# A change to a kernel

A Trainium2 kernel in raw Bass. Each change is traced through the code before it is run; then its result is given, and at the end why.

## The inputs

From the reference program:

~~~python
kernel_name = 'mk_decoder_postln_d1_seqx_r4_54f300'
~~~

The reference program's inputs, by name, type and shape:

~~~text
x: float32 [1, 2048, 256]
ctx_1024: float32 [1, 1601, 256]
L0_attn_wq: float32 [256, 256]
L0_attn_bq: float32 [256]
L0_attn_wk: float32 [256, 256]
L0_attn_bk: float32 [256]
L0_attn_wv: float32 [256, 256]
L0_attn_bv: float32 [256]
L0_attn_wo: float32 [256, 256]
L0_attn_bo: float32 [256]
L0_xattn_learnable_matrix: float32 [256, 256]
L0_ffn_shared_w1: float32 [1024, 256]
L0_ffn_shared_w2: float32 [256, 1024]
L0_ffn_experts_w1: float32 [8, 1024, 256]
L0_ffn_experts_w2: float32 [8, 256, 1024]
L0_ffn_gate_w: float32 [8, 256]
~~~

## The kernel

This version passes the check below. Parts that the changes do not touch are left out, as marked.

~~~python
import numpy as np
import concourse.bass as bass
from concourse import mybir
from contextlib import ExitStack
S = 2048
D = 256
H = 16
DH = D // H
CTX = 1601
HID = 1024
NE = 8
P = 128
DC = D // P
NT = S // P
QB = 512
NQ = S // QB
TPQ = QB // P
HC = HID // P
CT = (CTX + P - 1) // P
CLAST = CTX - (CT - 1) * P
EPS = 1e-5
NEG = -1.0e30
WSCALE = 256.0
SLOTS = 4
MROW = 96
ZROW = SLOTS * DH
NSTACK = 4
QUADS = [(qb, 4 * k) for qb in range(NQ) for k in range(qb + 1)]
NQUAD = len(QUADS)
PIECES = [(t, c, min(QB, (t + 1) * P - c)) for t in range(NT) for c in range(0, (t + 1) * P, QB)]
NPIECE = len(PIECES)
PIECES_OF_QUAD = [5, 5, 5, 5, 4, 4, 4, 4, 4, 0]
assert sum(PIECES_OF_QUAD) == NPIECE and len(PIECES_OF_QUAD) == NQUAD
VW = 32
def decoder_layer(nc, x, xT, ctx_n, ctxT, wq, wk, wv, wo, b_qk, bv, bo, lm, w1T, w2T, gT, out):
    f32, f16, bf16, u32 = mybir.dt.float32, mybir.dt.float16, mybir.dt.bfloat16, mybir.dt.uint32
    ALU = mybir.AluOpType
    ACT = mybir.ActivationFunctionType
    X = mybir.AxisListType.X
    q_split = nc.dram_tensor("q_split", (2, D, S), f16).ap()
    k_split = nc.dram_tensor("k_split", (2, D, S), f16).ap()
    whole = ExitStack()
    with whole:
        def keep(name, shape, dt):
            return whole.enter_context(nc.sbuf_tensor(name, shape, dt))
# ... lines 46 to 52 left out
        attn = keep("attn", [P, NT, DH + D], f32)
        with ExitStack() as two:
            values = two.enter_context(nc.sbuf_tensor("values", [P, H, NT, VW], f32))
            qstack = two.enter_context(nc.sbuf_tensor("qstack", [P, NSTACK, S], f16))
            kstack = two.enter_context(nc.sbuf_tensor("kstack", [P, NSTACK, S], f16))
            project(nc, f32, f16, ALU, ACT, x, xT, ctx_n, ctxT, wq, wk, wv, wo, b_qk, bv, bo, lm, gT,
                    q_split, k_split, res, wo_split, xm, gate_split, bo_rows, ident32, eps_col,
                    attn, values, qstack, kstack)
            attend(nc, f32, f16, bf16, ALU, ACT, X, q_split, k_split, ident32, attn, values, qstack, kstack)
        with ExitStack() as three:
            x2T = three.enter_context(nc.sbuf_tensor("x2T", [P, 2, DC, S], f16))
            gates = three.enter_context(nc.sbuf_tensor("gates", [P, NT, NE + 1], f32))
            mix(nc, f32, f16, u32, ALU, ACT, res, attn, wo_split, xm, gate_split, bo_rows, ident32,
                eps_col, x2T, gates)
            feed_forward(nc, f32, f16, ALU, ACT, res, x2T, gates, eps_col, w1T, w2T, out)
def project(nc, f32, f16, ALU, ACT, x, xT, ctx_n, ctxT, wq, wk, wv, wo, b_qk, bv, bo, lm, gT,
            q_split, k_split, res, wo_split, xm, gate_split, bo_rows, ident32, eps_col,
            attn, values, qstack, kstack):
    es = ExitStack()
    with es:
        def sb(name, shape, dt):
            return es.enter_context(nc.sbuf_tensor(name, shape, dt))
        def sem(name):
            return es.enter_context(nc.semaphore(name))
# ... lines 77 to 90 left out
        proj = [es.enter_context(nc.psum_tensor(f"proj{i}", [P, QB], f32)) for i in range(2)]
        vps = [es.enter_context(nc.psum_tensor(f"vps{i}", [P, D], f32)) for i in range(2)]
        tps = [es.enter_context(nc.psum_tensor(f"tps{i}", [P, D], f32)) for i in range(2)]
        mps = es.enter_context(nc.psum_tensor("mps", [P, DC, D], f32))
# ... lines 95 to 104 left out
        def _(sp):
            for c in range(DC):
                sp.dma_start(xT_sb[:, c, :], xT[c * P:(c + 1) * P, :]).then_inc(xT_in, 16)
            for n, w in enumerate((wq, wk, wv, wo)):
                sp.dma_start(w_in[:, n], w.rearrange("(c p) n -> p c n", p=P)).then_inc(w_loaded, 16)
            sp.dma_start(res[:], x.rearrange("(t p) d -> p t d", p=P)).then_inc(res_in, 16)
            for q in range(NQ):
                for n in range(4):
                    sp.wait_ge(qk_lo, 4 * q + n + 1)
                    what, c = n // 2, n % 2
                    for half in range(2):
                        sp.dma_start((q_split, k_split)[what][half, c * P:(c + 1) * P, q * QB:(q + 1) * QB],
                                     qk16[:, n, half, :]).then_inc(qk_stored[n], 16)
            sp.wait_ge(res_in, 16)
            for n in range(4):
                sp.wait_ge(qk_stored[n], 16 * 2 * NQ)
        @block.scalar
        def _(act):
            nc.scalar.dma_start(b_cols[:], b_qk).then_inc(small_in, 16)
            nc.scalar.dma_start(g_in[:], gT.rearrange("(c p) n -> p c n", p=P)).then_inc(small_in, 16)
            nc.scalar.dma_start(bo_rows[:], bo.partition_broadcast(P)).then_inc(small_in, 16)
            nc.scalar.dma_start(bv_rows[:], bv.partition_broadcast(P)).then_inc(small_in, 16)
            for c in range(DC):
                nc.scalar.dma_start(ctxT_sb[:, c, :], ctxT[c * P:(c + 1) * P, :]).then_inc(ctx_in, 16)
            nc.scalar.dma_start(lm_sb[:], lm.rearrange("(c p) n -> p c n", p=P)).then_inc(ctx_in, 16)
            nc.scalar.dma_start(ctx_sb[:, 0:CT - 1, :], ctx_n[0:(CT - 1) * P, :].rearrange("(t p) d -> p t d", p=P)).then_inc(ctx_in, 16)
            nc.scalar.dma_start(ctx_sb[0:CLAST, CT - 1, :], ctx_n[(CT - 1) * P:CTX, :]).then_inc(ctx_in, 16)
            act.wait_ge(small_in, 16 * 4)
            nc.scalar.activation(bq_scaled[:], b_cols[:, 0], ACT.Copy, scale=0.25).then_inc(bias_scaled, 1)
            act.wait_ge(bias_scaled, 1)
            for g in range(4 * NQ):
                what, c = (g % 4) // 2, g % 2
                act.wait_ge(qk_ready, g + 1)
                if g >= 2:
                    act.wait_ge(qk_lo, g - 1)
                nc.scalar.activation(qk32[:, g % 2], proj[g % 2][:], ACT.Identity,
                                     bias=bq_scaled[:, c:c + 1] if what == 0 else b_cols[:, 1, c:c + 1],
                                     scale=DH ** -0.5 if what == 0 else 1.0).then_inc(qk_copied, 1)
            for t in range(CT):
                n = P if t < CT - 1 else CLAST
                act.wait_ge(t_ready, t + 1)
                nc.scalar.activation(t_act[0:n, t], tps[t % 2][0:n], ACT.Gelu).then_inc(t_done, 1)
        @block.gpsimd
        def _(pool):
            nc.gpsimd.memset(ident32[:], 0.0).then_inc(pool_zeroed, 1)
            nc.gpsimd.memset(eps_col[:], EPS).then_inc(pool_done, 1)
            nc.gpsimd.memset(values[:, :, :, DH:VW], 0.0).then_inc(pool_zeroed, 1)
            pool.wait_ge(pool_zeroed, 2)
            nc.gpsimd.affine_select(out=ident32[:], in_=ident32[:], compare_op=ALU.not_equal, fill=1.0,
                                    base=0, pattern=[[-1, P]], channel_multiplier=1).then_inc(pool_done, 1)
            nc.gpsimd.memset(values[:, :, :, DH:DH + 1], 1.0).then_inc(pool_done, 1)
            pool.wait_ge(pool_done, 3)
        @block.vector
        def _(dve):
            def split(hi, lo, whole_, n):
                nc.vector.tensor_copy(hi, whole_).then_inc(hi_done, 1)
                dve.wait_ge(hi_done, n)
                nc.vector.tensor_tensor(lo, whole_, hi, ALU.subtract).then_inc(split_done, 1)
            nc.vector.memset(kstack[ZROW:P], 0.0).then_inc(stacks_set, 1)
            nc.vector.memset(qstack[ZROW:P], 0.0).then_inc(stacks_set, 1)
            dve.wait_ge(stacks_set, 1)
            nc.vector.memset(kstack[MROW:MROW + 1], 1.0).then_inc(stacks_set, 1)
            dve.wait_ge(w_loaded, 16 * 4)
            for n in range(2):
                split(w_split[:, n, 0], w_split[:, n, 1], w_in[:, n], n + 1)
            dve.wait_ge(xT_in, 16 * DC)
            for q in range(NQ):
                cols = slice(q * QB, (q + 1) * QB)
                split(x_split[:, 0, :, cols], x_split[:, 1, :, cols], xT_sb[:, :, cols], 3 + q)
            split(w_split[:, 2, 0], w_split[:, 2, 1], w_in[:, 2], 3 + NQ)
            split(wo_split[:, 0], wo_split[:, 1], w_in[:, 3], 4 + NQ)
            dve.wait_ge(small_in, 16 * 4)
            split(gate_split[:, 0], gate_split[:, 1], g_in[:], 5 + NQ)
            for g in range(4 * NQ):
                dve.wait_ge(qk_copied, g + 1)
                if g >= 4:
                    dve.wait_ge(qk_stored[g % 4], 32 * (g // 4))
                nc.vector.tensor_copy(qk16[:, g % 4, 0], qk32[:, g % 2]).then_inc(qk_hi, 1)
                dve.wait_ge(qk_hi, g + 1)
                nc.vector.tensor_tensor(qk16[:, g % 4, 1], qk32[:, g % 2], qk16[:, g % 4, 0],
                                        ALU.subtract).then_inc(qk_lo, 1)
            for t in range(NT):
                dve.wait_ge(v_ready, t + 1)
                nc.vector.tensor_tensor(values[:, :, t, 0:DH], vps[t % 2][:].rearrange("p (h d) -> p h d", d=DH),
                                        bv_rows[:].rearrange("p (h d) -> p h d", d=DH), ALU.add).then_inc(v_done, 1)
            dve.wait_ge(m_ready, 1)
            nc.vector.tensor_copy(xm[:], mps[:]).then_inc(m_copied, 1)
        @block.tensor
        def _(pe):
            products = [(0, 0), (0, 1), (1, 0)]
            for g in range(4 * NQ):
                q, what, c = g // 4, (g % 4) // 2, g % 2
                pe.wait_ge(split_done, 3 + q)
                if g >= 2:
                    pe.wait_ge(qk_copied, g - 1)
                n = 0
                for k in range(DC):
                    for a, b in products:
                        mm = nc.tensor.matmul(proj[g % 2][:], w_split[:, what, a, k, c * P:(c + 1) * P],
                                              x_split[:, b, k, q * QB:(q + 1) * QB], start=(n == 0), stop=(n == 5))
                        n += 1
                mm.then_inc(qk_ready, 1)
            pe.wait_ge(split_done, 3 + NQ)
            for t in range(NT):
                if t >= 2:
                    pe.wait_ge(v_done, t - 1)
                n = 0
                for k in range(DC):
                    for a, b in products:
                        mm = nc.tensor.matmul(vps[t % 2][:], x_split[:, a, k, t * P:(t + 1) * P],
                                              w_split[:, 2, b, k], start=(n == 0), stop=(n == 5))
                        n += 1
                mm.then_inc(v_ready, 1)
            pe.wait_ge(ctx_in, 16 * 5)
            for t in range(CT):
                n = P if t < CT - 1 else CLAST
                if t >= 2:
                    pe.wait_ge(t_done, t - 1)
                for k in range(DC):
                    mm = nc.tensor.matmul(tps[t % 2][0:n], ctxT_sb[:, k, t * P:t * P + n], lm_sb[:, k],
                                          start=(k == 0), stop=(k == DC - 1))
                mm.then_inc(t_ready, 1)
            for c in range(DC):
                for t in range(CT):
                    n = P if t < CT - 1 else CLAST
                    pe.wait_ge(t_done, t + 1)
                    mm = nc.tensor.matmul(mps[:, c], t_act[0:n, t, c * P:(c + 1) * P], ctx_sb[0:n, t],
                                          start=(t == 0), stop=(t == CT - 1))
            mm.then_inc(m_ready, 1)
def attend(nc, f32, f16, bf16, ALU, ACT, X, q_split, k_split, ident32, attn, values, qstack, kstack):
    es = ExitStack()
    with es:
        def sb(name, shape, dt):
            return es.enter_context(nc.sbuf_tensor(name, shape, dt))
        def sem(name):
            return es.enter_context(nc.semaphore(name))
        ident16 = sb("ident16", [P, P], bf16)
        hide_keys = sb("hide_keys", [P, P], bf16)
        hide_queries = sb("hide_queries", [P, P], bf16)
        zeros16 = sb("zeros16", [P, P], bf16)
        ones16 = sb("ones16", [P, QB], bf16)
        fold = sb("fold", [P, VW], f32)
        probs = sb("probs", [P, 2, TPQ * QB], f32)
# ... lines 248 to 253 left out
        scores = [es.enter_context(nc.psum_tensor(f"scores{i}", [P, 2 * QB], f32)) for i in range(2)]
        piece = [es.enter_context(nc.psum_tensor(f"piece{i}", [P, QB], f32)) for i in range(2)]
        acc = es.enter_context(nc.psum_tensor("acc", [P, QB], f32))
        misc = es.enter_context(nc.psum_tensor("misc", [P, QB], f32))
        folded = misc[:, 0:TPQ * VW].rearrange("p (t v) -> p t v", v=VW)
        maxT = misc[0:NT, 256:256 + P]
        const_zero, const_done = sem("const_zero"), sem("const_done")
        stack_in = [sem(f"stack_in{n}") for n in range(NSTACK)]
# ... lines 262 to 264 left out
        max_found, maxT_ready, max_row_ready = sem("max_found"), sem("maxT_ready"), sem("max_row_ready")
        v_ready, pv_done, acc_copied = sem("v_ready"), sem("pv_done"), sem("acc_copied")
        folded_ready, inv_ready, normed = sem("folded_ready"), sem("inv_ready"), sem("normed")
        half_width = []
        for qb, k0 in QUADS:
# ... lines 270 to 273 left out
        def _(sp):
            def load_stack(h, slot):
                for s in range(SLOTS):
                    for dst, src, half in ((qstack, q_split, s // 2), (kstack, k_split, s % 2)):
                        sp.dma_start(dst[s * DH:(s + 1) * DH, slot, :],
                                     src[half, bass.ds(h * DH, DH), :]).then_inc(stack_in[slot], 16)
            def load_max(slot, n):
                sp.wait_ge(max_row_ready, n)
                sp.dma_start(qstack[MROW:MROW + 1, slot, :], max_row[:, :]).then_inc(max_in, 16)
            for h in range(NSTACK):
                load_stack(h, h)
            load_max(0, 1)
            def turn(i, last):
                for j in range(NSTACK):
                    if not (last and j == NSTACK - 1):
                        load_max((j + 1) % NSTACK, i + j + 2)
                    if not last:
                        sp.wait_ge(scores_ready, i * (2 * NQUAD) + 2 * NQUAD * (j + 1))
                        load_stack(i + (j + NSTACK), j)
            with sp.Fori(0, H // NSTACK - 1) as k:
                turn(k * NSTACK, False)
            turn(H - NSTACK, True)
        @block.gpsimd
        def _(pool):
            nc.gpsimd.memset(ident16[:], 0.0).then_inc(const_zero, 1)
            nc.gpsimd.memset(hide_keys[:], 0.0).then_inc(const_zero, 1)
            nc.gpsimd.memset(hide_queries[:], 0.0).then_inc(const_zero, 1)
            nc.gpsimd.memset(zeros16[:], 0.0).then_inc(const_done, 1)
            nc.gpsimd.memset(ones16[:], 1.0).then_inc(const_done, 1)
            nc.gpsimd.memset(fold[:], 0.0).then_inc(const_zero, 1)
            nc.gpsimd.memset(v_head[:, 1], 1.0).then_inc(const_done, 1)
            nc.gpsimd.memset(partial[:], NEG * 10.0).then_inc(const_done, 1)
            pool.wait_ge(const_zero, 4)
            nc.gpsimd.affine_select(out=ident16[:], in_=ident16[:], compare_op=ALU.not_equal, fill=1.0,
                                    base=0, pattern=[[-1, P]], channel_multiplier=1).then_inc(const_done, 1)
            nc.gpsimd.affine_select(out=hide_keys[:], in_=hide_keys[:], compare_op=ALU.is_ge, fill=NEG,
                                    base=0, pattern=[[-1, P]], channel_multiplier=1).then_inc(const_done, 1)
            nc.gpsimd.affine_select(out=hide_queries[:], in_=hide_queries[:], compare_op=ALU.is_ge, fill=NEG,
                                    base=0, pattern=[[1, P]], channel_multiplier=-1).then_inc(const_done, 1)
            for r in range(P // VW):
                pool.wait_ge(const_zero, 4 + r)
                nc.gpsimd.affine_select(out=fold[:], in_=fold[:], compare_op=ALU.not_equal, fill=1.0,
                                        base=-VW * r, pattern=[[-1, VW]], channel_multiplier=1).then_inc(const_zero, 1)
            pool.wait_ge(const_zero, 4 + P // VW)
            def copy_values(h, n, slot, first):
                if not first:
                    pool.wait_ge(pv_done, n * NQUAD - NQUAD + 1)
                nc.gpsimd.tensor_copy(v_head[:, slot], values[:, bass.ds(h, 1)].rearrange("p o t v -> p (o t) v")).then_inc(v_ready, 1)
            copy_values(0, 0, 0, True)
            copy_values(1, 1, 1, False)
            with pool.Fori(1, H // 2) as k:
                for j in range(2):
                    copy_values(k * 2 + j, k * 2 + j, j, False)
        @block.scalar
        def _(act):
            act.wait_ge(const_done, 7)
            for half in range(2):
                for j in range(2):
                    at = (2 * half + j) * QB
                    fill = nc.scalar.activation(probs[:, 1, at:at + QB], ones16[:], ACT.Copy)
                fill.then_inc(exp_done, 1)
            def head(h, last):
                for s, (qb, k0) in enumerate(QUADS):
                    for half in range(2):
                        w = sum(half_width[s][half])
                        act.wait_ge(scores_ready, h * (2 * NQUAD) + (2 * s + half + 1))
                        if half == 0:
                            act.wait_ge(pv_done, h * NQUAD + s)
                        nc.scalar.activation(probs[:, s % 2, half * 2 * QB:half * 2 * QB + w],
                                             scores[half][:, 0:w], ACT.Exp).then_inc(exp_done, 1)
                    for b in range(NQ):
                        if b < NQ - 1 and s == LAST_QUAD[b] + 1:
                            act.wait_ge(pv_done, h * NQUAD + LAST_QUAD[b] + 2)
                            act.wait_ge(folded_ready, h * NQ + b)
                            nc.scalar.activation(acc_sb[:, b % 2], acc[:], ACT.Copy).then_inc(acc_copied, 1)
                    if s == 0:
                        act.wait_ge(pv_done, h * NQUAD + 1)
                        act.wait_ge(folded_ready, h * NQ)
                        nc.scalar.activation(acc_sb[:, (NQ - 1) % 2], acc[:], ACT.Copy).then_inc(acc_copied, 1)
            with act.Fori(0, H) as h:
                head(h, False)
            act.wait_ge(pv_done, H * NQUAD + 1)
            act.wait_ge(folded_ready, H * NQ)
            nc.scalar.activation(acc_sb[:, (NQ - 1) % 2], acc[:], ACT.Copy).then_inc(acc_copied, 1)
        @block.tensor
        def _(pe):
            pe.wait_ge(const_done, 7)
            pe.wait_ge(const_zero, 4 + P // VW)
            def form_piece(h, slot, n):
                t, c, w = PIECES[n]
                bank = piece[n % 2]
                if not (isinstance(h, int) and h == 0 and n < 2):
                    pe.wait_ge(piece_done, h * NPIECE + (n - 1))
                diagonal = c + w == (t + 1) * P
                mm = nc.tensor.matmul(bank[:, 0:w], qstack[0:MROW, slot, t * P:(t + 1) * P],
                                      kstack[0:MROW, slot, c:c + w], start=True, stop=not diagonal)
                if diagonal:
                    mm = nc.tensor.matmul(bank[:, w - P:w], ident16[:], hide_keys[:], start=False, stop=True)
                mm.then_inc(piece_ready, 1)
            pe.wait_ge(stack_in[0], STACK_DMAS)
            for n in range(NPIECE):
                form_piece(0, 0, n)
            pe.wait_ge(max_found, 1)
            nc.tensor.transpose(maxT, neg_max[:], ident32[:]).then_inc(maxT_ready, 1)
            def scores_half(h, slot, s, half):
                qb, k0 = QUADS[s]
                pe.wait_ge(exp_done, h * (2 * NQUAD) + (2 * s + half + 1))
                at = 0
                for j in (2 * half, 2 * half + 1):
                    w = half_width[s][half][j % 2]
                    kt = k0 + j
                    diagonal = k0 == qb * TPQ
                    mm = nc.tensor.matmul(scores[half][:, at:at + w], kstack[0:MROW + 1, slot, kt * P:(kt + 1) * P],
                                          qstack[0:MROW + 1, slot, (qb + 1) * QB - w:(qb + 1) * QB],
                                          start=True, stop=not diagonal)
                    if diagonal:
                        mm = nc.tensor.matmul(scores[half][:, at:at + P], ident16[:], hide_queries[:],
                                              start=False, stop=True)
                    at += w
                mm.then_inc(scores_ready, 1)
            def weigh(h, slot, s, exps):
                qb, k0 = QUADS[s]
                pe.wait_ge(exp_done, exps)
                first, last = k0 == 0, s == LAST_QUAD[qb]
                if first:
                    pe.wait_ge(acc_copied, h * NQ + (qb + 1))
                    pe.wait_ge(v_ready, h + 1)
                if qb == 0:
                    nc.tensor.matmul(acc[:], zeros16[:], ones16[:], start=True, stop=False)
                for j in range(TPQ):
                    w = half_width[s][j // 2][j % 2]
                    at = j // 2 * 2 * QB + (0 if j % 2 == 0 else half_width[s][j // 2][0])
                    mm = nc.tensor.matmul(acc[VW * j:VW * (j + 1), QB - w:QB], v_head[:, slot, k0 + j],
                                          probs[:, s % 2, at:at + w], start=first and qb > 0, stop=last)
                mm.then_inc(pv_done, 1)
            def fold_block(n, qb):
                pe.wait_ge(acc_copied, n)
                pe.wait_ge(normed, n - 1)
                for t in range(TPQ):
                    mm = nc.tensor.matmul(folded[:, t], acc_sb[:, qb % 2, t * P:(t + 1) * P], fold[:],
                                          start=True, stop=True)
                mm.then_inc(folded_ready, 1)
            nc.tensor.matmul(acc[:], zeros16[:], ones16[:], start=True, stop=False)
            def head(i, j, last):
                h = i + j
                slot, next_slot = j, (j + 1) % NSTACK
                piece_n = 0
                pe.wait_ge(max_in, h * 16 + 16)
                if not last:
                    pe.wait_ge(stack_in[next_slot], (i // NSTACK + 1 + (j + 1) // NSTACK) * STACK_DMAS
                               if isinstance(i, int) else i * (STACK_DMAS // NSTACK) + (1 + (j + 1) // NSTACK) * STACK_DMAS)
                for s in range(NQUAD):
                    todo = 0 if last else PIECES_OF_QUAD[s]
                    def some(m):
                        nonlocal piece_n, todo
                        for _ in range(min(m, todo)):
                            form_piece(h + 1, next_slot, piece_n)
                            piece_n += 1
                            todo -= 1
                    scores_half(h, slot, s, 0)
                    some(2)
                    scores_half(h, slot, s, 1)
                    some(2)
                    if s == NQUAD - 1 and not last:
                        pe.wait_ge(max_found, h + 2)
                        pe.wait_ge(normed, h * NQ + NQ)
                        nc.tensor.transpose(maxT, neg_max[:], ident32[:]).then_inc(maxT_ready, 1)
                    if s == 0:
                        weigh(None, (j + 1) % 2, NQUAD - 1, h * (2 * NQUAD) + 2)
                    else:
                        weigh(h, j % 2, s - 1, h * (2 * NQUAD) + (2 * s + 2))
                    some(5)
                    if s == 1:
                        fold_block(h * NQ + 1, NQ - 1)
                    for b in range(NQ - 1):
                        if s == LAST_QUAD[b] + 2:
                            fold_block(h * NQ + (b + 2), b)
            turns(pe, head)
            weigh(None, (H - 1) % 2, NQUAD - 1, H * 2 * NQUAD + 2)
            fold_block(H * NQ + 1, NQ - 1)
        @block.vector
        def _(dve):
            dve.wait_ge(const_done, 7)
            def reduce_piece(h, n):
                t, c, w = PIECES[n]
                dve.wait_ge(piece_ready, h * NPIECE + (n + 1))
                nc.vector.tensor_reduce(out=partial[:, t, c // QB:c // QB + 1], in_=piece[n % 2][:, 0:w],
                                        axis=X, op=ALU.max).then_inc(piece_done, 1)
            def find_max(h):
                dve.wait_ge(piece_done, h * NPIECE + NPIECE)
                nc.vector.tensor_reduce(out=neg_max[:], in_=partial[:], axis=X, op=ALU.max, negate=True).then_inc(max_found, 1)
            def copy_max(h, first):
                dve.wait_ge(maxT_ready, h + 1)
                if not first:
                    dve.wait_ge(max_in, h * 16)
                nc.vector.tensor_copy(max_row[:], maxT).then_inc(max_row_ready, 1)
            def norm_block(h, n, qb, pad):
                dve.wait_ge(folded_ready, n)
                nc.vector.reciprocal(inv[:], folded[:, :, DH:DH + 1]).then_inc(inv_ready, 1)
                dve.wait_ge(inv_ready, n)
                nc.vector.tensor_tensor(attn[:, qb * TPQ:(qb + 1) * TPQ, bass.ds(h * DH + pad * DH, DH)],
                                        folded[:, :, 0:DH], inv[:].broadcast_to([P, TPQ, DH]), ALU.mult).then_inc(normed, 1)
            for n in range(NPIECE):
                reduce_piece(0, n)
            find_max(0)
            copy_max(0, True)
            def head(i, j, last):
                h = i + j
                piece_n = 0
                for s in range(NQUAD):
                    if not last:
                        for _ in range(PIECES_OF_QUAD[s]):
                            reduce_piece(h + 1, piece_n)
                            piece_n += 1
                    if s == NQUAD - 2 and not last:
                        find_max(h + 1)
                    for b in range(NQ - 1):
                        if s == LAST_QUAD[b] + 2:
                            norm_block(h, h * NQ + (b + 2), b, 1)
                    if s == 1:
                        norm_block(h, h * NQ + 1, NQ - 1, 0)
                    if s == NQUAD - 1 and not last:
                        copy_max(h + 1, False)
            turns(dve, head)
            norm_block(H, H * NQ + 1, NQ - 1, 0)
LAST_QUAD = [max(s for s, (b, _) in enumerate(QUADS) if b == qb) for qb in range(NQ)]
STACK_DMAS = 16 * 2 * SLOTS
def turns(engine, head):
    with engine.Fori(0, H // NSTACK - 1) as k:
        for j in range(NSTACK):
            head(k * NSTACK, j, False)
    for j in range(NSTACK):
        head(H - NSTACK, j, j == NSTACK - 1)
def mix(nc, f32, f16, u32, ALU, ACT, res, attn, wo_split, xm, gate_split, bo_rows, ident32,
        eps_col, x2T, gates):
    es = ExitStack()
    with es:
        def sb(name, shape, dt):
            return es.enter_context(nc.sbuf_tensor(name, shape, dt))
        def sem(name):
            return es.enter_context(nc.semaphore(name))
        yT = sb("yT", [P, 2, 2, DC, QB], f16)
        yT32 = sb("yT32", [P, 2, DC, QB], f32)
        summed = sb("summed", [P, 2, TPQ, D], f32)
        stats = sb("stats", [P, 2, TPQ, 6], f32)
        mean_var = sb("mean_var", [P, 2, TPQ, 2], f32)
        sd = sb("sd", [P, 2, TPQ], f32)
# ... lines 521 to 531 left out
        tps = [es.enter_context(nc.psum_tensor(f"turned{i}", [P, DC, QB], f32)) for i in range(2)]
        ops = [es.enter_context(nc.psum_tensor(f"ops{i}", [P, TPQ, D], f32)) for i in range(2)]
# ... lines 534 to 537 left out
        NI = 3 * NQ
        NM = 2 * NQ
        block = es.enter_context(nc.Block())
        def halves(n):
            if n < NM:
                return yT[:, n % 2]
            g = n - NM
            return x2T[:, :, :, g * QB:(g + 1) * QB]
        def los(n):
            return n + 1 if n < NQ else n + 1 - NQ
        @block.tensor
        def _(pe):
            def wait_read(n):
                pe.wait_ge(hi_done, n + 1)
                if n // NQ != 1:
                    pe.wait_ge(lo_done, los(n))
            def turn(n):
                step, g = divmod(n, NQ)
                if n >= 2:
                    wait_read(n - 2)
                if step:
                    pe.wait_ge(ln_done, (n - NQ + 1))
                for c in range(DC):
                    for t in range(TPQ):
                        tile = g * TPQ + t
                        src = attn[:, tile, DH + c * P:DH + (c + 1) * P] if step == 0 else res[:, tile, c * P:(c + 1) * P]
                        mm = nc.tensor.transpose(tps[n % 2][:, c, t * P:(t + 1) * P], src, ident32[:])
                mm.then_inc(turned, 1)
            def multiply(n):
                step = n // NQ
                w = (wo_split, xm, gate_split)[step]
                width = D if step < 2 else NE
                wait_read(n)
                if n >= 2:
                    pe.wait_ge(added, n - 1)
                for t in range(TPQ):
                    if step == 1:
                        for k in range(DC):
                            mm = nc.tensor.matmul(ops[n % 2][:, t], yT32[:, n % 2, k, t * P:(t + 1) * P], w[:, k],
                                                  start=(k == 0), stop=(k == DC - 1))
                        continue
                    m = 0
                    for k in range(DC):
                        for a, b in ((0, 0), (0, 1), (1, 0)):
                            mm = nc.tensor.matmul(ops[n % 2][:, t, 0:width], halves(n)[:, a, k, t * P:(t + 1) * P],
                                                  w[:, b, k], start=(m == 0), stop=(m == 5))
                            m += 1
                mm.then_inc(product, 1)
            turn(0)
            for n in range(NI):
                if n + 1 < NI:
                    turn(n + 1)
                multiply(n)
        @block.scalar
        def _(act):
            def hi(n):
                act.wait_ge(turned, n + 1)
                if 2 <= n < NM:
                    act.wait_ge(product, n - 1)
                nc.scalar.activation(yT32[:, n % 2] if n // NQ == 1 else halves(n)[:, 0], tps[n % 2][:],
                                     ACT.Copy).then_inc(hi_done, 1)
            hi(0)
            for n in range(NI):
                if n + 1 < NI:
                    hi(n + 1)
                if n < NM:
                    act.wait_ge(aggr_done, TPQ * (n + 1))
                    if n >= 2:
                        act.wait_ge(rstd_done, n - 1)
                    nc.scalar.activation(sd[:, n % 2], mean_var[:, n % 2, :, 1], ACT.Sqrt, bias=eps_col[:]).then_inc(sd_done, 1)
            act.wait_ge(vstep, 1)
            nc.scalar.activation(gap_exp[:], gap[:], ACT.Exp).then_inc(exp_done, 1)
        @block.gpsimd
        def _(pool):
            for g in range(NQ):
                nc.gpsimd.tensor_tensor(res[:, g * TPQ:(g + 1) * TPQ], res[:, g * TPQ:(g + 1) * TPQ],
                                        bo_rows[:].rearrange("p (o d) -> p o d", o=1).broadcast_to([P, TPQ, D]), ALU.add).then_inc(biased, 1)
            nc.gpsimd.iota(experts[:], pattern=[[0, 1], [1, NE]], base=0, channel_multiplier=0,
                           allow_small_or_imprecise_dtypes=True).then_inc(experts_ready, 1)
            for n in range(NM):
                pool.wait_ge(rstd_done, n + 1)
                pool.wait_ge(added, n + 1)
                g = n % NQ
                for t in range(TPQ):
                    ln = nc.gpsimd.tensor_scalar(res[:, g * TPQ + t], summed[:, n % 2, t], mean_var[:, n % 2, t, 0:1],
                                                 rstd[:, n % 2, t:t + 1], ALU.subtract, ALU.mult)
                ln.then_inc(ln_done, 1)
        @block.vector
        def _(dve):
            def lo(n):
                if n // NQ == 1:
                    return
                dve.wait_ge(hi_done, n + 1)
                nc.vector.tensor_tensor(halves(n)[:, 1], tps[n % 2][:], halves(n)[:, 0], ALU.subtract).then_inc(lo_done, 1)
            lo(0)
            for n in range(NI):
                if n + 1 < NI:
                    lo(n + 1)
                step, g = divmod(n, NQ)
                tiles = slice(g * TPQ, (g + 1) * TPQ)
                dve.wait_ge(product, n + 1)
                if step == 2:
                    nc.vector.tensor_copy(logits[:, tiles], ops[n % 2][:, :, 0:NE]).then_inc(added, 1)
                    continue
                if step == 0:
                    dve.wait_ge(biased, g + 1)
                else:
                    dve.wait_ge(ln_done, n - NQ + 1)
                if n >= 2:
                    dve.wait_ge(ln_done, n - 1)
                nc.vector.tensor_tensor(summed[:, n % 2], ops[n % 2][:], res[:, tiles], ALU.add).then_inc(added, 1)
                dve.wait_ge(added, n + 1)
                if n >= 2:
                    dve.wait_ge(sd_done, n - 1)
                for t in range(TPQ):
                    nc.vector.bn_stats(stats[:, n % 2, t], summed[:, n % 2, t]).then_inc(stats_done, 1)
                for t in range(TPQ):
                    dve.wait_ge(stats_done, n * TPQ + t + 1)
                    nc.vector.bn_aggr(mean_var[:, n % 2, t], stats[:, n % 2, t]).then_inc(aggr_done, 1)
                dve.wait_ge(sd_done, n + 1)
                nc.vector.reciprocal(rstd[:, n % 2], sd[:, n % 2]).then_inc(rstd_done, 1)
            dve.wait_ge(added, NI)
            for t in range(NT):
                nc.vector.max(top[:, t], logits[:, t]).then_inc(top_done, 1)
            for t in range(NT):
                dve.wait_ge(top_done, t + 1)
                nc.vector.max_index(top_at[:, t], top[:, t], logits[:, t]).then_inc(top_done, 1)
            nc.vector.tensor_tensor(gap[:], top[:, :, 1:2], top[:, :, 0:1], ALU.subtract).then_inc(vstep, 1)
            dve.wait_ge(top_done, 2 * NT)
            nc.vector.tensor_copy(at32[:], top_at[:, :, 0:2]).then_inc(vstep, 1)
            dve.wait_ge(exp_done, 1)
            nc.vector.tensor_scalar(den[:], gap_exp[:], 1.0, WSCALE, ALU.add, ALU.mult).then_inc(vstep, 1)
            dve.wait_ge(vstep, 3)
            nc.vector.reciprocal(pair[:, :, 0:1], den[:]).then_inc(vstep, 1)
            dve.wait_ge(vstep, 4)
            nc.vector.tensor_tensor(pair[:, :, 1:2], pair[:, :, 0:1], gap_exp[:], ALU.mult).then_inc(vstep, 1)
            dve.wait_ge(experts_ready, 1)
            for r in range(2):
                nc.vector.tensor_tensor(hot[:, r], experts[:].broadcast_to([P, NT, NE]),
                                        at32[:, :, r:r + 1].broadcast_to([P, NT, NE]), ALU.is_equal).then_inc(vstep, 1)
            dve.wait_ge(vstep, 7)
            for r in range(2):
                nc.vector.tensor_tensor(hot[:, r], hot[:, r], pair[:, :, r:r + 1].broadcast_to([P, NT, NE]),
                                        ALU.mult).then_inc(vstep, 1)
            nc.vector.memset(gates[:, :, NE:NE + 1], 1.0 / WSCALE).then_inc(vstep, 1)
            dve.wait_ge(vstep, 10)
            nc.vector.tensor_tensor(gates[:, :, 0:NE], hot[:, 0], hot[:, 1], ALU.add).then_inc(vstep, 1)
def feed_forward(nc, f32, f16, ALU, ACT, res, x2T, gates, eps_col, w1T, w2T, out):
    es = ExitStack()
    with es:
        def sb(name, shape, dt):
            return es.enter_context(nc.sbuf_tensor(name, shape, dt))
        def sem(name):
            return es.enter_context(nc.semaphore(name))
        NX = NE + 1
# ... lines 693 to 697 left out
        hid = sb("hid", [P, 2, 2, HC, QB], f16)
        stats = sb("f_stats", [P, NT, 6], f32)
        mean_var = sb("f_mean_var", [P, NT, 2], f32)
        sd = sb("f_sd", [P, NT], f32)
        rstd = sb("f_rstd", [P, NT], f32)
        final = sb("final", [P, NT, D], f32)
        hps = [es.enter_context(nc.psum_tensor(f"hps{i}", [P, QB], f32)) for i in range(2)]
        yps = [es.enter_context(nc.psum_tensor(f"yps{i}", [P, TPQ, D], f32)) for i in range(2)]
        w1_loaded, w2_loaded, w_hi, w_lo = sem("w1_loaded"), sem("w2_loaded"), sem("w_hi"), sem("w_lo")
        h_ready, silu_done, hid_hi, hid_lo = sem("h_ready"), sem("silu_done"), sem("hid_hi"), sem("hid_lo")
        y_ready, y_added = sem("y_ready"), sem("y_added")
        stats_done, aggr_done, sd_done, rstd_done, final_done, stored = (
            sem("f_stats_done"), sem("f_aggr_done"), sem("f_sd_done"), sem("f_rstd_done"), sem("final_done"), sem("stored"))
        block = es.enter_context(nc.Block())
        def per_expert(engine, body):
            with engine.Fori(0, NE // 2) as k:
                for j in range(2):
                    body(k * 2, j, False)
            body(NE, 0, True)
        @block.sync
        def _(sp):
            def load(e):
                sp.dma_start(w1_in[:], w1T[bass.ds(e, 1)].rearrange("o (c p) h -> p (o c) h", p=P)).then_inc(w1_loaded, 16)
                sp.dma_start(w2_in[:], w2T[bass.ds(e, 1)].rearrange("o (c p) d -> p (o c) d", p=P)).then_inc(w2_loaded, 16)
            load(0)
            with sp.Fori(1, NX) as e:
                sp.wait_ge(w_lo, e * 2)
                load(e)
            for b in range(NQ):
                sp.wait_ge(final_done, TPQ * (b + 1))
                sp.dma_start(out[b * QB:(b + 1) * QB, :].rearrange("(t p) d -> p t d", p=P),
                             final[:, b * TPQ:(b + 1) * TPQ]).then_inc(stored, 16)
            sp.wait_ge(stored, 16 * NQ)
        @block.gpsimd
        def _(pool):
            for e in range(NX):
                slot = e % 2
                if e >= 2:
                    pool.wait_ge(y_ready, e * NQ - NQ)
                pool.wait_ge(w1_loaded, e * 16 + 16)
                nc.gpsimd.tensor_scalar(w1[:, slot, 0], w1_in[:], WSCALE, None, ALU.mult).then_inc(w_hi, 1)
                pool.wait_ge(w2_loaded, e * 16 + 16)
                nc.gpsimd.tensor_scalar(w2[:, slot, 0], w2_in[:], WSCALE, None, ALU.mult).then_inc(w_hi, 1)
        @block.scalar
        def _(act):
            def activate(n, b):
                for j in range(HC):
                    act.wait_ge(h_ready, n * HC + (j + 1))
                    if not (isinstance(n, int) and n == 0 and j < 2):
                        act.wait_ge(hid_lo, n * HC + (j - 1))
                    nc.scalar.activation(hid32[:, j % 2], hps[j % 2][:], ACT.Silu, scale=1.0 / WSCALE).then_inc(silu_done, 1)
                    if j == 0 and not (isinstance(n, int) and n < 2):
                        act.wait_ge(y_ready, n - 1)
                    act.wait_ge(silu_done, n * HC + (j + 1))
                    nc.scalar.activation(hid[:, b % 2, 0, j], hid32[:, j % 2], ACT.Copy).then_inc(hid_hi, 1)
            activate(0, 0)
            def expert(i, j, last):
                for b in range(NQ):
                    if not (last and b == NQ - 1):
                        activate(i * NQ + (j * NQ + b + 1), b + 1)
            per_expert(act, expert)
            for b in range(NQ):
                act.wait_ge(aggr_done, TPQ * (b + 1))
                nc.scalar.activation(sd[:, b * TPQ:(b + 1) * TPQ], mean_var[:, b * TPQ:(b + 1) * TPQ, 1], ACT.Sqrt,
                                     bias=eps_col[:]).then_inc(sd_done, 1)
        @block.tensor
        def _(pe):
            def widen(e, slot, n, b):
                if b == 0:
                    pe.wait_ge(w_hi, e * 2 + 2)
                    pe.wait_ge(w_lo, e * 2 + 2)
                for j in range(HC):
                    if not (isinstance(n, int) and n == 0 and j < 2):
                        pe.wait_ge(silu_done, n * HC + (j - 1))
                    m = 0
                    for k in range(DC):
                        for a, c in ((0, 0), (0, 1), (1, 0)):
                            mm = nc.tensor.matmul(hps[j % 2][:], w1[:, slot, a, k, j * P:(j + 1) * P],
                                                  x2T[:, c, k, b * QB:(b + 1) * QB], start=(m == 0), stop=(m == 5))
                            m += 1
                    mm.then_inc(h_ready, 1)
            def narrow(slot, n, b):
                pe.wait_ge(hid_hi, n * HC + HC)
                pe.wait_ge(hid_lo, n * HC + HC)
                for t in range(TPQ):
                    m = 0
                    for j in range(HC):
                        for a, c in ((0, 0), (0, 1), (1, 0)):
                            mm = nc.tensor.matmul(yps[b % 2][:, t], hid[:, b % 2, a, j, t * P:(t + 1) * P],
                                                  w2[:, slot, c, j], start=(m == 0), stop=(m == 3 * HC - 1))
                            m += 1
                mm.then_inc(y_ready, 1)
            widen(0, 0, 0, 0)
            def expert(i, j, last):
                for b in range(NQ):
                    n = i * NQ + (j * NQ + b)
                    if b < NQ - 1:
                        widen(i + j, j, n + 1, b + 1)
                    elif not last:
                        widen(i + j + 1, 1 - j, n + 1, 0)
                    narrow(j, n, b)
            per_expert(pe, expert)
        @block.vector
        def _(dve):
            def weights(e, which, slot):
                dve.wait_ge(w_hi, e * 2 + (which + 1))
                src, dst = ((w1_in, w1), (w2_in, w2))[which]
                nc.vector.scalar_tensor_tensor(out=dst[:, slot, 1], in0=src[:], scalar=WSCALE, in1=dst[:, slot, 0],
                                               op0=ALU.mult, op1=ALU.subtract).then_inc(w_lo, 1)
            def second_halves(n, b):
                for j in range(HC):
                    dve.wait_ge(hid_hi, n * HC + (j + 1))
                    nc.vector.tensor_tensor(hid[:, b % 2, 1, j], hid32[:, j % 2], hid[:, b % 2, 0, j], ALU.subtract).then_inc(hid_lo, 1)
            weights(0, 0, 0)
            weights(0, 1, 0)
            second_halves(0, 0)
            def expert(i, j, last):
                for b in range(NQ):
                    n = i * NQ + (j * NQ + b)
                    if not (last and b == NQ - 1):
                        second_halves(n + 1, b + 1)
                    dve.wait_ge(y_ready, n + 1)
                    if not (isinstance(n, int) and n < NQ):
                        dve.wait_ge(y_added, n * TPQ)
                    for t in range(TPQ):
                        tile = b * TPQ + t
                        nc.vector.scalar_tensor_tensor(out=res[:, tile], in0=yps[b % 2][:, t],
                                                       scalar=gates[:, tile, NE:NE + 1] if last else gates[:, tile, bass.ds(i + j, 1)],
                                                       in1=res[:, tile], op0=ALU.mult, op1=ALU.add).then_inc(y_added, 1)
                    if b < 2 and not last:
                        weights(i + j + 1, b, 1 - j)
            per_expert(dve, expert)
            for t in range(NT):
                dve.wait_ge(y_added, NX * NQ * TPQ - NT + t + 1)
                nc.vector.bn_stats(stats[:, t], res[:, t]).then_inc(stats_done, 1)
            for t in range(NT):
                dve.wait_ge(stats_done, t + 1)
                nc.vector.bn_aggr(mean_var[:, t], stats[:, t]).then_inc(aggr_done, 1)
            for b in range(NQ):
                tiles = slice(b * TPQ, (b + 1) * TPQ)
                dve.wait_ge(sd_done, b + 1)
                nc.vector.reciprocal(rstd[:, tiles], sd[:, tiles]).then_inc(rstd_done, 1)
                dve.wait_ge(rstd_done, b + 1)
                for t in range(b * TPQ, (b + 1) * TPQ):
                    nc.vector.tensor_scalar(final[:, t], res[:, t], mean_var[:, t, 0:1], rstd[:, t:t + 1],
                                            ALU.subtract, ALU.mult).then_inc(final_done, 1)
def kernel(**inputs):
    import numpy as np
    import concourse.bacc as bacc
    from concourse import mybir
    from concourse.bass_utils import run_bass_kernel_spmd
    a = {k: np.asarray(v) for k, v in inputs.items()}
# ... lines 850 to 862 left out
    arrays = {k: np.ascontiguousarray(v) for k, v in arrays.items()}
    nc = bacc.Bacc("TRN2", target_bir_lowering=False, num_devices=1)
    args = {k: nc.dram_tensor(k, v.shape, mybir.dt.from_np(v.dtype), kind="ExternalInput").ap() for k, v in arrays.items()}
    out = nc.dram_tensor("out", (S, D), mybir.dt.float32, kind="ExternalOutput").ap()
# ... lines 867 to 870 left out
~~~

## The check

Each version is built for the chip and then run in the instruction-level simulator with its race detector on. The run must end, and the outputs must be finite and agree with the reference within bounds. A version can fail by a data race, a semaphore race, a deadlock, NaN or inf, wrong values, a read of memory that it has not written, or a refusal by the build. The simulator fills memory that was never written with NaN and refuses most reads of bytes that still belong to an earlier tile.

## Change 1, to the kernel above

~~~diff
--- before.py
+++ after.py
@@ -317,7 +317,7 @@
             pool.wait_ge(const_zero, 4 + P // VW)
             def copy_values(h, n, slot, first):
                 if not first:
-                    pool.wait_ge(pv_done, n * NQUAD - NQUAD + 1)
+                    pool.wait_ge(pv_done, n * NQUAD - (NQUAD - 2))
                 nc.gpsimd.tensor_copy(v_head[:, slot], values[:, bass.ds(h, 1)].rearrange("p o t v -> p (o t) v")).then_inc(v_ready, 1)
             copy_values(0, 0, 0, True)
             copy_values(1, 1, 1, False)
@@ -338,22 +338,22 @@
                         w = sum(half_width[s][half])
                         act.wait_ge(scores_ready, h * (2 * NQUAD) + (2 * s + half + 1))
                         if half == 0:
-                            act.wait_ge(pv_done, h * NQUAD + s)
+                            act.wait_ge(pv_done, h * NQUAD + (s + 1))
                         nc.scalar.activation(probs[:, s % 2, half * 2 * QB:half * 2 * QB + w],
                                              scores[half][:, 0:w], ACT.Exp).then_inc(exp_done, 1)
                     for b in range(NQ):
                         if b < NQ - 1 and s == LAST_QUAD[b] + 1:
-                            act.wait_ge(pv_done, h * NQUAD + LAST_QUAD[b] + 2)
-                            act.wait_ge(folded_ready, h * NQ + b)
+                            act.wait_ge(pv_done, h * NQUAD + (LAST_QUAD[b] + 3))
+                            act.wait_ge(folded_ready, h * NQ + (b + 1))
                             nc.scalar.activation(acc_sb[:, b % 2], acc[:], ACT.Copy).then_inc(acc_copied, 1)
                     if s == 0:
-                        act.wait_ge(pv_done, h * NQUAD + 1)
-                        act.wait_ge(folded_ready, h * NQ)
+                        act.wait_ge(pv_done, h * NQUAD + 2)
+                        act.wait_ge(folded_ready, h * NQ + 1)
                         nc.scalar.activation(acc_sb[:, (NQ - 1) % 2], acc[:], ACT.Copy).then_inc(acc_copied, 1)
             with act.Fori(0, H) as h:
                 head(h, False)
-            act.wait_ge(pv_done, H * NQUAD + 1)
-            act.wait_ge(folded_ready, H * NQ)
+            act.wait_ge(pv_done, H * NQUAD + 2)
+            act.wait_ge(folded_ready, H * NQ + 1)
             nc.scalar.activation(acc_sb[:, (NQ - 1) % 2], acc[:], ACT.Copy).then_inc(acc_copied, 1)
         @block.tensor
         def _(pe):
@@ -370,6 +370,8 @@
                 if diagonal:
                     mm = nc.tensor.matmul(bank[:, w - P:w], ident16[:], hide_keys[:], start=False, stop=True)
                 mm.then_inc(piece_ready, 1)
+            nc.tensor.matmul(acc[:], zeros16[:], ones16[:], start=True, stop=False).then_inc(pv_done, 1)
+            nc.tensor.matmul(misc[:, 0:P], zeros16[:], ident16[:], start=True, stop=True).then_inc(folded_ready, 1)
             pe.wait_ge(stack_in[0], STACK_DMAS)
             for n in range(NPIECE):
                 form_piece(0, 0, n)
@@ -408,12 +410,11 @@
                 mm.then_inc(pv_done, 1)
             def fold_block(n, qb):
                 pe.wait_ge(acc_copied, n)
-                pe.wait_ge(normed, n - 1)
+                pe.wait_ge(normed, n)
                 for t in range(TPQ):
                     mm = nc.tensor.matmul(folded[:, t], acc_sb[:, qb % 2, t * P:(t + 1) * P], fold[:],
                                           start=True, stop=True)
                 mm.then_inc(folded_ready, 1)
-            nc.tensor.matmul(acc[:], zeros16[:], ones16[:], start=True, stop=False)
             def head(i, j, last):
                 h = i + j
                 slot, next_slot = j, (j + 1) % NSTACK
@@ -436,7 +437,7 @@
                     some(2)
                     if s == NQUAD - 1 and not last:
                         pe.wait_ge(max_found, h + 2)
-                        pe.wait_ge(normed, h * NQ + NQ)
+                        pe.wait_ge(normed, h * NQ + (NQ + 1))
                         nc.tensor.transpose(maxT, neg_max[:], ident32[:]).then_inc(maxT_ready, 1)
                     if s == 0:
                         weigh(None, (j + 1) % 2, NQUAD - 1, h * (2 * NQUAD) + 2)
@@ -454,6 +455,7 @@
         @block.vector
         def _(dve):
             dve.wait_ge(const_done, 7)
+            nc.vector.memset(attn[:, :, 0:DH], 0.0).then_inc(normed, 1)
             def reduce_piece(h, n):
                 t, c, w = PIECES[n]
                 dve.wait_ge(piece_ready, h * NPIECE + (n + 1))
@@ -468,7 +470,7 @@
                     dve.wait_ge(max_in, h * 16)
                 nc.vector.tensor_copy(max_row[:], maxT).then_inc(max_row_ready, 1)
             def norm_block(h, n, qb, pad):
-                dve.wait_ge(folded_ready, n)
+                dve.wait_ge(folded_ready, n + 1)
                 nc.vector.reciprocal(inv[:], folded[:, :, DH:DH + 1]).then_inc(inv_ready, 1)
                 dve.wait_ge(inv_ready, n)
                 nc.vector.tensor_tensor(attn[:, qb * TPQ:(qb + 1) * TPQ, bass.ds(h * DH + pad * DH, DH)],
@@ -808,6 +810,7 @@
                 for j in range(HC):
                     dve.wait_ge(hid_hi, n * HC + (j + 1))
                     nc.vector.tensor_tensor(hid[:, b % 2, 1, j], hid32[:, j % 2], hid[:, b % 2, 0, j], ALU.subtract).then_inc(hid_lo, 1)
+            nc.vector.memset(stats[:, 0], 0.0).then_inc(y_added, 1)
             weights(0, 0, 0)
             weights(0, 1, 0)
             second_halves(0, 0)
@@ -817,8 +820,7 @@
                     if not (last and b == NQ - 1):
                         second_halves(n + 1, b + 1)
                     dve.wait_ge(y_ready, n + 1)
-                    if not (isinstance(n, int) and n < NQ):
-                        dve.wait_ge(y_added, n * TPQ)
+                    dve.wait_ge(y_added, n * TPQ + 1)
                     for t in range(TPQ):
                         tile = b * TPQ + t
                         nc.vector.scalar_tensor_tensor(out=res[:, tile], in0=yps[b % 2][:, t],
@@ -828,7 +830,7 @@
                         weights(i + j + 1, b, 1 - j)
             per_expert(dve, expert)
             for t in range(NT):
-                dve.wait_ge(y_added, NX * NQ * TPQ - NT + t + 1)
+                dve.wait_ge(y_added, NX * NQ * TPQ - NT + t + 2)
                 nc.vector.bn_stats(stats[:, t], res[:, t]).then_inc(stats_done, 1)
             for t in range(NT):
                 dve.wait_ge(stats_done, t + 1)
~~~

### Trace

**Step 1. Hunks in order.**
1. Pool `copy_values`: `pv_done` threshold rises by 1 (`n*10-9` to `n*10-8`); guards `v_head`.
2. ACT `head` and tail: every `pv_done` and `folded_ready` threshold rises by 1; guards `probs`, `acc`, `acc_sb`.
3. PE start: the zeroing matmul into `acc` moves here and increments `pv_done`; a new matmul writes `misc[:, 0:P]` and increments `folded_ready`.
4. `fold_block`: `normed` threshold `n-1` becomes `n`; the old `acc` zeroing matmul is removed.
5. PE head: `normed` threshold before the `maxT` transpose rises by 1.
6. DVE start: new memset of `attn[:, :, 0:DH]`, increments `normed`.
7. `norm_block`: `folded_ready` threshold rises by 1.
8. `feed_forward` DVE: new memset of `stats[:, 0]`, increments `y_added`.
9. `y_added` wait becomes unconditional, `n*TPQ + 1`.
10. Final `y_added` wait rises by 1.

Lines of decoder_layer, attend's buffer declarations and kernel are left out; nothing below rests on them.

**Step 2. `pv_done`.** Constants: NQUAD = 1+2+3+4 = 10, LAST_QUAD = [0, 2, 5, 9]. One seed increment precedes all `weigh` increments. In head h, step s, PE's `weigh` is number h*10+s+1, so it now brings `pv_done` to h*10+s+2.
- The waits on it are pool's one and ACT's four. All are raised by 1.
- Pool, n=1: waits 2, the dummy `weigh` of h=0, s=0, which reads `v_head[:, 1]`. For n=2: waits 12, the `weigh` at h=1, s=0, the last reader of slot 0. For n=15: 142, the `weigh` at h=14, s=0, last reader of slot 1 for head 13.
- ACT exp, h=0, s=0: waits 1, the seed. At s=5: waits 6, `weigh` number 5, which read quad 3 in `probs[:, 1]`, the slot now overwritten.
- Tail: waits 162. Total increments are 1 + 160 + 1 = 162, so it is reachable.
All increments come from PE matmuls. The Trainium skill, TensorE: Matmul & The Clock Gate, states that matmuls start and end in program order. Each threshold therefore names one instruction, the same one as before except where it names the seed.

**Step 3. `folded_ready`.** The seed gives 1; `fold_block(n)` brings it to n+1. Fold numbering: h*4+1 at s=1, h*4+2 at s=2, h*4+3 at s=4, h*4+4 at s=7, and 65 at the tail.
- ACT h=0, s=0 waits 1, the seed. ACT h=0, b=0 waits 1 as well.
- h=0, b=1 (s=3) waits 2, which is fold 1, the reader of `acc_sb[:, 1]`, the slot about to be written.
- Tail waits 65, fold 64; the total is 66.
- `norm_block(n)` waits n+1, fold n; the last waits 66.
The counts match one for one.

**Step 4. The new `misc` matmul.** Operands `zeros16` [128,128] and `ident16` [128,128] are bf16 in SBUF; the output is 128 f32 columns of one PSUM bank. This is legal for PE.
- Does it collide in the `misc` bank? Its columns 0:128 are exactly `folded`; `maxT` sits at 256:384. The first DVE read of the bank is `copy_max(0)`, behind `maxT_ready >= 1`, incremented by a later PE transpose.
- Does its `start=True` spoil a group? Every fold matmul has `start=True, stop=True`, so nothing accumulates there.
- Are its inputs written? Pool increments `const_done` seven times: `zeros16`, `ones16`, `v_head`, `partial`, and three selects. `pe.wait_ge(const_done, 7)` precedes both new matmuls and covers `zeros16`, `ones16` and the `ident16` select.

**Step 5. The moved `acc` matmul.** It carried no wait in its old place. Between its new place and the first `weigh`, PE writes `piece`, `misc` and `scores`, each its own PSUM tensor; `acc` is [P, 512] f32, one whole bank, so no other start clears its bits. The dummy `weigh` (qb=3, `first` false, start false) adds onto the zeros as before. ACT first reads `acc` after `pv_done >= 2`, which follows both writes.

**Step 6. `normed` and the `attn` memset.** The memset gives 1; `norm_block(n)` brings it to n+1.
- `fold_block(1)` waits 1, the memset. `fold_block(n)` waits n, meaning norm n-1 has finished reading `folded`.
- The transpose at s=9 waits h*4+5, norm h*4+4, done by DVE at s=7. For h=14 it is 61; total 66.
- Is the memset ordered with the other write to those bytes? `norm_block(0, 1, 3, 0)` writes `attn[:, 12:16, 0:16]`. It waits `folded_ready >= 2`, fold 1, which waited `normed >= 1`. The chain closes the write-after-write.
- `mix` reads `attn[:, tile, DH + c*P : ...]`, so columns 0:16 are never consumed. `project` has no printed access to `attn`.
- All `normed` increments are DVE instructions on a FIFO queue, so no threshold is ambiguous.

**Step 7. Any new cycle?** The three seeds depend only on `const_done >= 7` and `const_zero >= 8`, which pool reaches before its first `pv_done` wait. Every other threshold names the same producer as before, so the wait graph in `attend` gains only edges to those seeds.

**Step 8. `y_added` in the expert loop.** `per_expert` passes `k * 2`, a loop register, for experts 0 to 7, so the old test `isinstance(n, int) and n < NQ` held for no trip: the tail has int n = 32..35. The old wait was in effect unconditional, with value 0 at n=0.
- n=0 waits 1, the memset. n=1 waits 5: memset plus four adds of block 0. n=17 waits 69. n=35 waits 141.
- Each value means all adds of blocks below n are complete, which covers the write to `res[:, tile]` at block n-4.
All these adds are earlier on DVE's own queue, so each wait is reachable.

**Step 9. Final wait and `stats[:, 0]`.** Total increments: 1 + 9*4*4 = 145. For t=0 the wait is 144-16+2 = 130: memset, 128 adds, then the last expert's add to tile 0. For t=15 it is 145, equal to the total.
- The memset and `bn_stats(stats[:, 0], ...)` write the same 24 bytes per partition; the wait for 130 includes the memset's increment.
- `f_stats` is a fresh [P, NT, 6] f32 SBUF tensor, written before any read; its DVE neighbour `weights(0, 0, 0)` touches other tensors.
- No other engine waits on `y_added` in the printed lines.

**Step 10. Weighing.** Four semaphores each gain one seed increment, and every wait on them moves by exactly one, ending at totals 162, 66, 66 and 145. No fault was found. The riskiest new access is the memset of `attn[:, :, 0:DH]` against the first `norm_block` write, closed by `pe.wait_ge(normed, n)` in `fold_block(1)` followed by `dve.wait_ge(folded_ready, n + 1)`. Next is the early write to the `misc` bank, closed by `dve.wait_ge(maxT_ready, h + 1)`. The version is expected to pass.

Verdict before the run: it passes the check (chance of passing: 88 in 100).

### Result

The version passed the check.

## Why change 1 passed

A near version failed with a data race:

~~~text
PsumBankConflict: PSUM bank conflict (core 0): DVE READ(misc) and the earlier PE WRITE(misc) both use PSUM bank 7, partitions 0-31, and nothing orders them: the earlier instruction is PE instruction #303 and engine DVE is only synchronized with PE instructions through #301.
Prior Instruction I-1186 :  PE Matmult out=[dt.float32@misc_set:[[512, 128], [1, 128]]] in=[dt.bfloat16@ident16_set:[[128, 128], [1, 128]], dt.bfloat16@zeros16_set:[[128, 128], [1, 128]]] start_tensor_calc=True stop_tensor_calc=True tile_size=(128, 128) tile_position=(0, 0)  update:S[folded_ready]++1
[cut]
~~~

From that version to this one:

~~~diff
--- before.py
+++ after.py
@@ -371,4 +371,6 @@
                     mm = nc.tensor.matmul(bank[:, w - P:w], ident16[:], hide_keys[:], start=False, stop=True)
                 mm.then_inc(piece_ready, 1)
+            nc.tensor.matmul(acc[:], zeros16[:], ones16[:], start=True, stop=False).then_inc(pv_done, 1)
+            nc.tensor.matmul(misc[:, 0:P], zeros16[:], ident16[:], start=True, stop=True).then_inc(folded_ready, 1)
             pe.wait_ge(stack_in[0], STACK_DMAS)
             for n in range(NPIECE):
@@ -414,6 +416,4 @@
                                           start=True, stop=True)
                 mm.then_inc(folded_ready, 1)
-            nc.tensor.matmul(acc[:], zeros16[:], ones16[:], start=True, stop=False).then_inc(pv_done, 1)
-            nc.tensor.matmul(misc[:, 0:P], zeros16[:], ident16[:], start=True, stop=True).then_inc(folded_ready, 1)
             def head(i, j, last):
                 h = i + j
~~~

The most fragile place was the new seed `nc.tensor.matmul(misc[:, 0:P], zeros16[:], ident16[:], ...)`. It writes columns 0:128 of the bank that also holds `maxT = misc[0:NT, 256:256 + P]`. The Trainium skill, PSUM — Partial Sum Buffer, states the deciding rule: two engines on one bank and 32-partition quadrant collide even at disjoint columns. Such a pair must be ordered.

Here the seed is issued ahead of `pe.wait_ge(stack_in[0], STACK_DMAS)`, and so ahead of the first `nc.tensor.transpose(maxT, ...)`. PE matmuls complete in program order. DVE's `dve.wait_ge(maxT_ready, h + 1)` in `copy_max` therefore covers the seed.

The near version issued both seeds after that transpose. Its message shows DVE synchronized with PE only through #301, while I-1186 is #303. That gap fits the transpose, then the `acc` seed, then the `misc` seed. The message does not name the DVE reader. The reads in `norm_block` wait for `folded_ready` to reach at least 2, and later `copy_max` calls wait for later transposes, so the code leaves only `nc.vector.tensor_copy(max_row[:], maxT)` in `copy_max(0, True)`, whose 16 partitions lie within the reported partitions 0-31 of bank 7. No wait there covered I-1186.

The old `acc` matmul stood safely in that late place because it writes another bank. A chip run of either version: not run.

The trace in hindsight. Step 4 decided it: it closed the `misc` bank by `maxT_ready >= 1` from a later PE transpose, the order the near version lacked. Steps 2, 3, 6 and 9 recount correctly, at totals 162, 66, 66 and 145.

Step 8 is true. Inside `Fori`, n is built from the loop register and is no int. The tail call `body(NE, 0, True)` passes `i = 8`, so n is an int 32..35 there, not below 4. The old test therefore held for no trip, and the thresholds 1, 5, 69 and 141 are right. 

No step rested on left-out lines.

To carry over. When a seed matmul is added only to pre-increment a semaphore, find the first other-engine access to its PSUM bank, at any columns. Check that this access waits on a PE instruction issued at or after the seed.
